# A change to a kernel

A Trainium2 kernel in raw Bass. Each change is traced through the code before it is run; then its result is given, and at the end why.

## The inputs

From the reference program:

~~~python
kernel_name = 'mk_gnn_resnorm_d2_gnn_r8_96c75d'
~~~

The reference program's inputs, by name, type and shape:

~~~text
x: float32 [12500, 64]
src: int32 [412500]
dst: int32 [412500]
edge_attr_2: float32 [412500, 2]
edge_attr_64: float32 [412500, 64]
L1_gnn_flux_Wh: float32 [3, 64, 64]
L1_gnn_flux_bh: float32 [3, 64]
L1_gnn_flux_Wo: float32 [64, 128]
L1_gnn_flux_bo: float32 [128]
L1_gnn_flux_ln_w: float32 [128]
L1_gnn_flux_ln_b: float32 [128]
L1_gnn_a_Wh: float32 [3, 64, 64]
L1_gnn_a_bh: float32 [3, 64]
L1_gnn_a_Wo: float32 [64, 64]
L1_gnn_a_bo: float32 [64]
L1_gnn_a_ln_w: float32 [64]
L1_gnn_a_ln_b: float32 [64]
~~~

## The kernel

This version passes the check below. Parts that the changes do not touch are left out, as marked.

~~~python
from contextlib import ExitStack, contextmanager
import concourse.bass as bass
import concourse.mybir as mybir
F32 = mybir.dt.float32
BF16 = mybir.dt.bfloat16
I32 = mybir.dt.int32
U8 = mybir.dt.uint8
FP8 = mybir.dt.float8e4
ALU = mybir.AluOpType
ACT = mybir.ActivationFunctionType
AX = mybir.AxisListType.X
P = 128
N = 12500
E = 412500
C = 64
K = 16
# ... lines 17 to 44 left out
JG = 14
# ... lines 46 to 50 left out
HE = 1024
TL = HE // P
HS = -(-E // HE)
SUB = HE // 2
SUBS = 2 * HS
# ... lines 56 to 60 left out
RB = 8
# ... lines 62 to 64 left out
DP = PAIRS - HQ
# ... lines 66 to 68 left out
PARTS = GC // GB
# ... lines 70 to 76 left out
DONE = (HS - RB - (HS - RB) % RB - DONE_LAG * RB) // RB
DONE_PEEL = RB + (HS - RB) % RB + DONE_LAG * RB
# ... lines 79 to 82 left out
class Chunk:
    def __init__(self, r, place, ring=NB):
        self.r, self.place, self.ring = r, place, ring
        self.c = r * ring + place
        self.b, self.b2 = place % ring, place % 2
        self.turn = r + place // ring
        self.turn2 = r * (ring // 2) + place // 2
        self.turn4 = r * (ring // 4) + place // 4
        self.fifth = r * (ring // 5) + place // 5
    def before(self):
        return Chunk(self.r, self.place - 1, self.ring)
    def back(self, k):
        return Chunk(self.r, self.place - k, self.ring)
def chunks(eng, body, total=CH, ring=NB, more=0):
    peel = ring + (total - ring) % ring + more * ring
    for c in range(peel):
        body(Chunk(0, c, ring))
    with eng.Fori(0, (total - peel) // ring) as r:
        for j in range(ring):
            body(Chunk(r, peel + j, ring))
# ... lines 103 to 122 left out
def build_program(nc, x, src, dst, nvec, fWh, fbh, fWo, fbo, flw, flb, aWh, abh, aWo, abo, alw, alb, out):
# ... lines 124 to 145 left out
    with top:
# ... lines 147 to 183 left out
        with nc.Else():
            nc.all_engine_barrier()
            with ExitStack() as ctx:
# ... lines 187 to 197 left out
                for layer, table in ((1, x), (2, X), (3, X)):
                    gcn_pass(nc, f"l{layer}", table, src_sb, keep, S, run_end)
                    node_sums(nc, f"n{layer}", S, X, run_end, carried, ident, goes_on, passes, ends_here,
# ... lines 201 to 370 left out
def find_nodes(nc, x, src, dst, nvec, XP, DST, SRC2, ET, NEAR16, BASE, BASE_F, src_f, node_ramp, rises, row_key, ident, ones,
               cnt, has, rcnt, end_idx, start_idx, beyond, src_at, near_at, slot_at, picked):
    with semaphores(nc) as sem_, ExitStack() as ctx:
# ... lines 374 to 391 left out
        base, base_i, after, gap = sb("base", [RR, 8]), sb("base_i", [RR, 8], I32), sb("after", [RR, 2], I32), sb("gap", [RR, 8])
# ... lines 393 to 420 left out
        def _(pool):
# ... lines 422 to 424 left out
            pool.iota(done_by[:, :], pattern=[[RB * HE, DONE]], base=(DONE_PEEL - RB) * HE, channel_multiplier=0,
# ... lines 426 to 692 left out
def gather_rows(pool, XP, src_at, rows, used, fetched, before, ahead=None):
# ... lines 694 to 704 left out
def first_layer(nc, SRC2, A, XP, XP2, parts, rcnt, cnt, ident, src_at, near_at, slot_at, picked, values):
    now, new = parts
    with semaphores(nc) as sem_, ExitStack() as ctx:
# ... lines 708 to 751 left out
        def _(sp):
# ... lines 753 to 768 left out
            for c in range(DP - 2, DP):
                store(Chunk(0, c, 2))
            sp.wait_ge(edge_made, HQ)
            sp.dma_start(XP2[:, 0:HQ * 6 * C], new[:, 0:2 * HQ, :].rearrange("p j c -> p (j c)")).then_inc(tabled, 16)
            for c in range(DP - 3, DP):
                table(Chunk(0, c, 2))
# ... lines 775 to 778 left out
        def _(dve):
# ... lines 780 to 788 left out
            def mean(o, sums, at):
                o.link(dve.tensor_reduce(xw[:, :, :], sums, AX, ALU.add))
# ... lines 791 to 832 left out
            trim(Chunk(0, 0, 2 * PARTS))
            chunks(dve, step, DP - 1, 2 * PARTS)
            step(Chunk(0, DP - 1, 2 * PARTS), False)
            for c in range(DP - 2, DP):
                finish(Chunk(0, c, 2 * PARTS))
        @block.tensor
        def _(pe):
# ... lines 840 to 844 left out
            def turn(h):
                pe.wait_ge(masked, h.c + 1)
                if not early(h, 1):
                    pe.wait_ge(slots_ready, h.c)
                for i in range(2):
                    mm = pe.matmul(turned_ps[:, i, :], picked[:, h.place % PICKS, :, :, i].rearrange("p j s -> p (j s)"),
                                   ident_bf[:, :], start=True, stop=True)
                mm.then_inc(turned, 1)
# ... lines 853 to 880 left out
            turn(Chunk(0, 0, 2 * PARTS))
            chunks(pe, step, DP - 1, 2 * PARTS)
            step(Chunk(0, DP - 1, 2 * PARTS), False)
            last = Chunk(0, DP - 1, 2 * PARTS)
# ... lines 885 to 887 left out
            for at in range(2 * J):
                dense(last, at // J, at % J)
        @block.scalar
        def _(act):
# ... lines 892 to 913 left out
            list_slots(Chunk(0, 0, 2))
            chunks(act, step, DP - 1, 2)
            step(Chunk(0, DP - 1, 2), False)
# ... lines 917 to 923 left out
def edge_sums(pe, b, sel, rows, edge_acc, sel_ready, fetched, edge_made, used, layer):
    m = b.place % PARTS
    pe.wait_ge(fetched[b.b2], 16 * 2 * GB * (layer * BLKS // 2 + b.turn2 + 1))
    pe.wait_ge(sel_ready, layer * BLKS + b.c + 1)
    if m == 0 and not early(b, 1):
        pe.wait_ge(edge_made, layer * HQ + b.fifth)
# ... lines 930 to 946 left out
        self.turn = h.r * ((2 * PARTS + 2) // RN) + place // RN
# ... lines 948 to 953 left out
def later_layers(nc, A, XP2, XP3, parts, rcnt, src_at, near_at, values, x, T5, Y3, eps_col, ident,
                 fWh, fbh, fWo, fbo, flw, flb, aWh):
    with semaphores(nc) as sem_, ExitStack() as ctx:
# ... lines 957 to 986 left out
        names = "squares rooted normed turned x_ready h_ready m_ready y_ready y_done o_ready o_used sq_ready var2 std_ready row_done y3_done x_copied"
# ... lines 988 to 997 left out
        def _(act):
# ... lines 999 to 1022 left out
            def node(it):
                act.wait_ge(sems["squares"], it.n + 1)
# ... lines 1025 to 1044 left out
        def _(sp):
            def load(h, layer):
                b = (h.b2 + layer) % 2
                if layer or not early(h, 2):
                    sp.wait_ge(summed, layer * DP + h.c - 1)
# ... lines 1050 to 1066 left out
            for c in range(DP - 4, DP):
                for it in items(Chunk(0, c, 2 * PARTS)):
# ... lines 1069 to 1072 left out
        def _(pe):
            def turn(it):
                pe.wait_ge(sems["normed"], it.n + 1)
                if from_item(it, 1):
                    pe.wait_ge(sems["x_ready"], it.n)
                pe.transpose(tp, xn[:, it.slot, :, :].rearrange("p j c -> p (j c)"), ident[:, :]).then_inc(sems["turned"], 1)
# ... lines 1079 to 1087 left out
            def last(it):
# ... lines 1089 to 1094 left out
            stages = (turn, first, lambda it: hidden(it, 1), lambda it: hidden(it, 2), last)
            def step(h, layer):
                b, now = (h.b2 + layer) % 2, parts[1 - layer]
                pe.wait_ge(brought[b], 16 * (layer * ((DP + 1 - b) // 2) + h.turn2 + 1))
                if not early(h, 2):
                    pe.wait_ge(made, layer * DP + h.c - 1)
                elif layer:
                    pe.wait_ge(made, layer * DP)
                    pe.wait_ge(edge_made, layer * HQ)
                pe.sem_inc(issued, 1)
                due = items(h.back(1)) if layer and not early(h, 1) else []
                for at in range(2 * J):
                    half, j = at // J, at % J
                    if at == J and not early(h, 1):
                        edge_sums(pe, h.back(1), sel, rows, edge_acc, sel_ready, fetched, edge_made, used, layer)
                    for it, begin in zip(due[::-1], (120, 20)):
                        if at >= begin and (at - begin) % 18 == 0 and (at - begin) // 18 < len(stages):
                            stages[(at - begin) // 18](it)
# ... lines 1113 to 1119 left out
            for it in items(Chunk(0, DP - 1, 2 * PARTS)):
                for run in stages:
                    run(it)
        @block.vector
        def _(dve):
# ... lines 1125 to 1133 left out
            def mean(o, sums, at, done):
                o.link(dve.tensor_reduce(xw[:, :, :], sums, AX, ALU.add))
# ... lines 1136 to 1150 left out
            for c in range(2):
                step(Chunk(0, c, 2 * PARTS))
# ... lines 1153 to 1168 left out
            for c in range(2, 2 * PARTS + 1):
                step(Chunk(0, c, 2 * PARTS))
            with dve.Fori(0, (DP - 1 - 2 * PARTS) // (2 * PARTS)) as r:
                for p in range(2 * PARTS):
                    step(Chunk(r, 2 * PARTS + 1 + p, 2 * PARTS))
# ... lines 1174 to 1205 left out
            def norm(it, sums, done):
# ... lines 1207 to 1210 left out
                oi.link(dve.tensor_reduce(xw[:, :, :], sums, AX, ALU.add))
# ... lines 1212 to 1214 left out
                def root():
                    dve.sem_inc(sems["squares"], 1)
# ... lines 1217 to 1219 left out
                layer_norm(oi, dve, own, square[:, :, :], stat[:, :], mean_col[:, :], eps_col, root, C)
# ... lines 1221 to 1239 left out
            nodes(Chunk(0, DP - 1, 2 * PARTS))
# ... lines 1241 to 1313 left out
                o.link(dve.tensor_copy(run_end[:, 0:C], carry[:, :]))
def mend(nc, sem_, ctx, tag, S, width, run_end, carried, ident, goes_on, passes, ends_here, lead_idx, mended):
    sem = lambda name: sem_(f"{tag}_m_{name}")
    sb = lambda name, shape, dt=F32: ctx.enter_context(nc.sbuf_tensor(f"{tag}_m_{name}", shape, dt))
    parts = [(lo, min(lo + P, width)) for lo in range(0, width, P)]
    n = len(parts)
    turned_ps = [ctx.enter_context(nc.psum_tensor(f"{tag}_m_turned{i}", [P, P], F32)) for i in range(n)]
    back_ps = [ctx.enter_context(nc.psum_tensor(f"{tag}_m_back{i}", [P, P], F32)) for i in range(n)]
    arriving = sb("arriving", [P, n, P])
    coming = sb("coming", [P, n, P])
    turned, swept, turned_back, order, set_ = (sem(s) for s in ("turned", "swept", "turned_back", "order", "set"))
    def pe_part(pe):
        for i, (lo, hi) in enumerate(parts):
            pe.transpose(turned_ps[i][0:hi - lo, :], run_end[:, lo:hi], ident[:, :]).then_inc(turned, 1)
        for i, (lo, hi) in enumerate(parts):
            w = hi - lo
            pe.wait_ge(swept, i + 1)
            pe.transpose(back_ps[i][:, 0:w], coming[0:w, i, :], ident[0:w, 0:w]).then_inc(turned_back, 1)
    def dve_part(dve):
        o = Chain(dve, order)
        for i, (lo, hi) in enumerate(parts):
            w = hi - lo
            dve.wait_ge(turned, i + 1)
            o.link(dve.memset(arriving[0:w, i, 0:1], 0.0))
            o.link(dve.tensor_tensor(arriving[0:w, i, 1:P], turned_ps[i][0:w, 0:P - 1], goes_on[0:w, 1:P], ALU.mult))
            o.link(dve.tensor_tensor_scan(coming[0:w, i, :], passes[0:w, :], arriving[0:w, i, :], 0.0, ALU.mult, ALU.add))
            dve.tensor_tensor(coming[0:w, i, :], coming[0:w, i, :], ends_here[0:w, :], ALU.mult).then_inc(swept, 1)
        for i, (lo, hi) in enumerate(parts):
            dve.wait_ge(turned_back, i + 1)
            dve.tensor_copy(carried[:, lo:hi], back_ps[i][:, 0:hi - lo]).then_inc(set_, 1)
    def pool_part(pool):
        pool.wait_ge(set_, n)
        pool.indirect_dma_start(S, bass.IndirectOffsetOnAxis(ap=lead_idx[:, 0:1], axis=0), carried[:, 0:width], None,
                                compute_op=ALU.add).then_inc(mended, 16)
        pool.wait_ge(mended, 16)
    return pe_part, dve_part, pool_part
def node_sums(nc, tag, S, X, run_end, carried, ident, goes_on, passes, ends_here, lead_idx, end_idx, rcnt):
    with semaphores(nc) as sem_, ExitStack() as ctx:
        sem = lambda name: sem_(f"{tag}_{name}")
        sb = lambda name, shape, dt=F32: ctx.enter_context(nc.sbuf_tensor(f"{tag}_{name}", shape, dt))
        sums = sb("sums", [P, J, C])
        mended, scaled, stored = sem("mended"), sem("scaled"), sem("stored")
        fetched = [sem(f"fetched{g}") for g in range(NG)]
        block = ctx.enter_context(nc.Block())
        pe_part, dve_part, pool_part = mend(nc, sem_, ctx, tag, S, C, run_end, carried, ident, goes_on,
                                            passes, ends_here, lead_idx, mended)
        @block.tensor
        def _(pe):
            pe_part(pe)
        @block.vector
        def _(dve):
            dve_part(dve)
            for g in range(NG):
                js = slice(g * JG, (g + 1) * JG)
                dve.wait_ge(fetched[g], 16 * JG)
                dve.tensor_tensor(sums[:, js, :], sums[:, js, :],
                                  rcnt[:, js].unsqueeze(2).broadcast_to([P, JG, C]), ALU.mult).then_inc(scaled, 1)
        @block.gpsimd
        def _(pool):
            pool_part(pool)
            for j in range(J):
                pool.indirect_dma_start(sums[:, j, :], None, S,
                                        bass.IndirectOffsetOnAxis(ap=end_idx[:, j:j + 1], axis=0))\
                    .then_inc(fetched[j // JG], 16)
        @block.sync
        def _(sp):
            for g in range(NG):
                sp.wait_ge(scaled, g + 1)
                sp.dma_start(X.rearrange("(j p) c -> p j c", p=P)[:, g * JG:(g + 1) * JG, :],
                             sums[:, g * JG:(g + 1) * JG, :]).then_inc(stored, 16)
            sp.wait_ge(stored, 16 * NG)
def layer_norm(o, dve, h, sq, stat, mean, eps_col, root, n):
    G = h.shape[1]
    wide = lambda col: col.unsqueeze(2).broadcast_to([P, G, n])
    o.link(dve.tensor_reduce(mean, h, AX, ALU.add))
    o.link(dve.tensor_scalar(mean, mean, 1.0 / n, None, ALU.mult))
    o.link(dve.tensor_tensor(h, h, wide(mean), ALU.subtract))
    o.link(dve.tensor_tensor(sq, h, h, ALU.mult))
    o.link(dve.tensor_reduce(stat, sq, AX, ALU.add))
    root()
# ... lines 1394 to 1401 stand in the diff
        sb = lambda name, shape, dt=F32: ctx.enter_context(nc.sbuf_tensor(f"edge_{name}", shape, dt))
        ps = lambda name, shape: ctx.enter_context(nc.psum_tensor(f"edge_{name}", shape, F32))
        rows = sb("rows", [P, RB, TL, W5])
        et = sb("et", [P, RB, 4, TL])
        near = sb("near", [WK, 4, HE], BF16)
        yd = sb("yd", [WK, 4, 2, 3 * C], BF16)
        sel_t = sb("sel_t", [WK, 2, HE], BF16)
        sel = sb("sel", [P, RB, 3, TL, NW])
        sel_r = sb("sel_r", [P, 2, TL, NW])
        yc = sb("yc", [P, 2, TL, C])
        hT = [sb(f"h{i}", [P, 2, 4 * P]) for i in range(3)]
        z, zx = sb("z", [P, 2, TL, W6]), sb("zx", [P, 2, TL, W6])
        sq = sb("sq", [P, TL, C])
        ssq = sb("ssq", [P, 2, TL])
        seg = sb("seg", [P, RB, W6])
        base_i = sb("base_i", [1, SUBS + 2], I32)
        base_f = sb("base_f", [P, SUBS + 2])
        gap = sb("gap", [P, SUBS])
        edge_of = sb("edge_of", [P, SUBS, 4])
        edge_now = sb("edge_now", [P, 2, 2, 4])
        in_quad = sb("in_quad", [P, 4])
        ramp = sb("ramp", [P, NW])
        thirds, part_id = sb("thirds", [P, NW]), sb("part_id", [P, 1])
        node_of = sb("node_of", [P, 1])
        W = sb("W", [P, 2, P])
        WO = sb("WO", [P, P])
        wo = sb("wo", [P, C])
        wmean = sb("wmean", [P, 1])
        bo = sb("bo", [P, C])
        bo_rest = sb("bo_rest", [P, C])
        bo_parts = sb("bo_parts", [P, 3, C], BF16)
        bo3 = sb("bo3", [P, TL, C], BF16)
        ones = sb("ones", [P, P], BF16)
        bh = sb("bh", [P, 3])
        node_sums, own = sb("node_sums", [P, 2, 4, W6]), sb("own", [P, 2, W5])
        res, mix, done_sq = sb("res", [P, 2, C]), sb("mix", [P, 2, C]), sb("done_sq", [P, 2, C])
        done_stat, done_mean, eps4_col = sb("done_stat", [P, 2]), sb("done_mean", [P, 2]), sb("eps4_col", [P, 1])
        alw_b, alb_b = sb("alw", [P, C]), sb("alb", [P, C])
        tp, zp = ps("tp", [P, 4 * P]), ps("zp", [P, TL, C])
        mp = [ps(f"mp{i}", [P, 4 * P]) for i in range(2)]
        seg_ps = [ps(f"seg{u}", [P, 512]) for u in range(2)]
        names = ("cleared loaded setup order_a order_b ramps issued y_made tp_made sel_made h0_made h1_made h2_made m1_made m2_made "
                 "zp_made z_made zp_used sq_made ssq_made std_made scaled seg_made seg_out stored padded storing base_in "
                 "done_in done_used done_squares done_rooted done_made done_out order_c")
        sems = {k: sem(k) for k in names.split()}
        ring = lambda name, n: [sem(f"{name}{b}") for b in range(n)]
        et_in, gathered = ring("et_in", RB), ring("gathered", RB)
        near_in, yd_in = ring("near_in", 4), ring("yd_in", 4)
        n_loaded = 16 * (2 * (2 + 3 + 1) + 4)
        block = ctx.enter_context(nc.Block())
        @block.sync
        def _(sp):
            L = sems["loaded"]
            sp.dma_start(base_i[:, :], BASE.rearrange("(o s) -> o s", o=1)[:, 0:SUBS + 2]).then_inc(sems["base_in"], 16)
            for c in range(AHEAD):
                sp.dma_start(et[:, c, :, :].rearrange("p f t -> p (f t)"),
                             ET[:, c % 4, c // 4 * 4 * TL:(c // 4 + 1) * 4 * TL]).then_inc(et_in[c], 16)
            sp.wait_ge(sems["cleared"], 3)
            for half in range(2):
                r = slice(C * half, C * half + C)
                for i in range(2):
                    sp.dma_start(W[r, i, r], aWh[i + 1, :, :]).then_inc(L, 16)
                for i in range(3):
                    sp.dma_start(bh[r, i:i + 1], abh[i, :].rearrange("(c o) -> c o", o=1)).then_inc(L, 16)
                sp.dma_start(wo[r, :], aWo).then_inc(L, 16)
            sp.dma_start(alw_b[:, :], alw.partition_broadcast(P)).then_inc(L, 16)
            sp.dma_start(alb_b[:, :], alb.partition_broadcast(P)).then_inc(L, 16)
            sp.dma_start(bo[:, :], abo.partition_broadcast(P)).then_inc(L, 16)
            sp.dma_start(base_f[:, :], BASE_F[0:SUBS + 2].partition_broadcast(P)).then_inc(L, 16)
            sp.wait_ge(sems["base_in"], 16)
            def base_of(s):
                return sp.value_load(base_i[0:1, bass.ds(s, 1)], min_val=0, max_val=N - 1)
            def store(h, u):
                sp.wait_ge(sems["seg_out"], 2 * h.c + u + 1)
                sp.sem_inc(sems["storing"], 1)
                if u == 0 and early(h, 1):
                    sp.wait_ge(sems["padded"], 16)
                else:
                    sp.wait_ge(sems["stored"], (2 * h.c + u) * 16)
                sp.sem_inc(sems["storing"], 1)
                sp.dma_start(ACC[bass.ds(base_of(2 * h.c + u), NW), :, :].rearrange("n k c -> k n c"),
                             seg[:, h.b % 4 * 2 + u, :]).then_inc(sems["stored"], 16)
            def step(h):
                if not early(h, BACK):
                    store(h.back(BACK), 0)
# ... lines 1487 to 1495 left out
                if not early(h, BACK):
                    store(h.back(BACK), 1)
                if not early(h, DONE_PEEL):
                    turn = (h.place - DONE_PEEL) % RB
                    if turn == 0:
                        sp.wait_ge(sems["stored"], (h.c - BACK) * 2 * 16)
# ... lines 1502 to 1506 left out
                        sp.dma_start(own[:, :, :], T5.rearrange("(j p) c -> p j c", p=P)[:, bass.ds(2 * h.r, 2), :]).then_inc(sems["done_in"], 16)
                    elif turn == 7:
                        sp.wait_ge(sems["done_made"], h.r + 1)
                        sp.sem_inc(sems["storing"], 1)
                        sp.dma_start(out[bass.ds(2 * P * h.r, 2 * P), :].rearrange("(j p) c -> p j c", p=P), res[:, :, :]).then_inc(sems["done_out"], 16)
            chunks(sp, step, HS, RB, DONE_LAG)
            for c in range(HS - BACK, HS):
                for u in range(2):
                    store(Chunk(0, c, RB), u)
            sp.wait_ge(sems["stored"], 2 * HS * 16)
            sp.wait_ge(sems["done_out"], DONE * 16 + 16)
        @block.gpsimd
        def _(pool):
            small = dict(allow_small_or_imprecise_dtypes=True)
            pool.iota(ramp[:, :], pattern=[[1, NW]], base=0, channel_multiplier=0, **small).then_inc(sems["ramps"], 1)
            pool.iota(thirds[:, :], pattern=[[3, NW]], base=3, channel_multiplier=0, **small).then_inc(sems["ramps"], 1)
            pool.iota(part_id[:, :], pattern=[[1, 1]], base=0, channel_multiplier=1, **small).then_inc(sems["ramps"], 1)
            pool.iota(in_quad[:, :], pattern=[[-NW, 4]], base=0, channel_multiplier=1, **small).then_inc(sems["ramps"], 1)
            def step(h):
                pool.wait_ge(et_in[h.b], 16 * (h.turn + 1))
                if not early(h, RB):
                    pool.wait_ge(sems["seg_made"], 2 * (h.c - RB + 1))
                pool.sem_inc(sems["issued"], 1)
                for t in range(TL):
                    pool.indirect_dma_start(rows[:, h.b, t, :], None, T5,
                                            bass.IndirectOffsetOnAxis(ap=et[:, h.b, 0, t:t + 1].bitcast(I32), axis=0))\
                        .then_inc(gathered[h.b], 16)
            chunks(pool, step, HS, RB)
        @block.tensor
        def _(pe):
            pe.wait_ge(sems["setup"], 1)
            def turn(h):
                pe.wait_ge(sems["y_made"], h.c + 1)
                pe.wait_ge(sems["sel_made"], h.c + 1)
                pe.wait_ge(yd_in[h.b % 4], 32 * (h.turn4 + 1))
                if not early(h, 1):
                    pe.wait_ge(sems["h0_made"], h.c)
                for pr in range(4):
                    to = tp[:, pr * P:(pr + 1) * P]
                    pe.matmul(to, yc[:, h.b % 2, 2 * pr:2 * pr + 2, :].rearrange("p t c -> p (t c)"), ident[:, :], is_transpose=True, start=True, stop=False)
                    for e in range(2):
                        t = 2 * pr + e
                        mm = pe.matmul(to, yd[:, h.b % 4, pr // 2, (1 - e) * C:(3 - e) * C], sel_t[:, h.b % 2, t * P:(t + 1) * P],
                                       start=False, stop=(e == 1))
                mm.then_inc(sems["tp_made"], 1)
            def layer(h, i):
                pe.wait_ge(sems[f"h{i - 1}_made"], h.c + 1)
                if not early(h, 1):
                    pe.wait_ge(sems[f"h{i}_made"], h.c)
                pe.matmul(mp[i - 1][:, :], W[:, i - 1, :], hT[i - 1][:, h.b % 2, :], start=True, stop=True)\
                    .then_inc(sems[f"m{i}_made"], 1)
            def last(h):
                pe.wait_ge(sems["h2_made"], h.c + 1)
                if not early(h, 1):
                    pe.wait_ge(sems["zp_used"], h.c)
                pe.matmul(zp[:, :, :].rearrange("p t c -> p (t c)"), ones[:, :], bo3[:, :, :].rearrange("p t c -> p (t c)"),
                          start=True, stop=False)
                for pr in range(4):
                    mm = pe.matmul(zp[:, 2 * pr:2 * pr + 2, :].rearrange("p t c -> p (t c)"), hT[2][:, h.b % 2, pr * P:(pr + 1) * P],
                                   WO[:, :], start=False, stop=(pr == 3))
                mm.then_inc(sems["zp_made"], 1)
            def sums(h):
                pe.wait_ge(sems["scaled"], h.c + 1)
                for u in range(2):
                    if not early(h, 1):
                        pe.wait_ge(sems["seg_out"], 2 * h.c + u - 1)
                    into = lambda q, w=W6: seg_ps[u][q * NW:(q + 1) * NW, 0:w]
                    for k in range(4):
                        t = 4 * u + k
                        row, first = rows[:, h.b, t, :], k == 0
                        pe.matmul(into(0), sel[:, h.b, 1, t, :], row[:, X_F0:X_F0 + W6], start=first, stop=False, tile_position=(0, 0))
                        pe.matmul(into(1), sel[:, h.b, 0, t, :], row[:, 0:W6], start=first, stop=False, tile_position=(0, NW))
                        pe.matmul(into(2), sel_r[:, h.b % 2, t, :], z[:, h.b % 2, t, :], start=first, stop=False, tile_position=(0, 2 * NW))
                        pe.matmul(into(3), sel_r[:, h.b % 2, t, :], zx[:, h.b % 2, t, :], start=first, stop=False, tile_position=(0, 3 * NW))
                        pe.matmul(into(0), sel[:, h.b, 2, t, :], row[:, X_F1:X_F1 + W6], start=False, stop=False, tile_position=(0, 0))
                    if u or not early(h, 1):
                        pe.wait_ge(sems["seg_out"], 2 * h.c + u)
                    before = seg[:, (h.b * 2 + u - 1) % RB, :]
                    for q in range(4):
                        mm = pe.matmul(seg_ps[u][q * NW:q * NW + 1, 0:W6], edge_now[:, h.b % 2, u, q:q + 1], before, start=False, stop=True,
# ... lines 1587 to 1602 stand in the diff
            act.dma_start(ACC[N:NP, :, :].rearrange("n k c -> n (k c)"),
                          seg[0:NP - N, 0:4, :].rearrange("p s c -> p (s c)")).then_inc(sems["padded"], 16)
            act.wait_ge(sems["padded"], 16)
            def take_y(h):
                act.wait_ge(gathered[h.b], 16 * TL * (h.turn + 1))
                if not early(h, 2):
                    act.wait_ge(sems["tp_made"], h.c - 1)
                act.activation(yc[:, h.b % 2, :, :], rows[:, h.b, :, X_Y:X_Y + C], ACT.Copy).then_inc(sems["y_made"], 1)
            def relu(h, i):
                act.wait_ge(sems["tp_made" if i == 0 else f"m{i}_made"], h.c + 1)
                if not early(h, 2):
                    act.wait_ge(sems["zp_made" if i == 2 else f"m{i + 1}_made"], h.c - 1)
                act.activation(hT[i][:, h.b % 2, :], (tp, mp[0], mp[1])[i][:, :], ACT.Relu, bias=bh[:, i:i + 1])\
                    .then_inc(sems[f"h{i}_made"], 1)
            def squares(h):
                act.wait_ge(sems["zp_made"], h.c + 1)
                if not early(h, 2):
                    act.wait_ge(sems["seg_made"], 2 * (h.c - 1))
                act.activation(z[:, h.b % 2, :, 0:C], zp[:, :, :], ACT.Copy).then_inc(sems["z_made"], 1)
                act.wait_ge(sems["z_made"], h.c + 1)
                if not early(h, 1):
                    act.wait_ge(sems["ssq_made"], h.c)
                act.activation(sq[:, :, :], z[:, h.b % 2, :, 0:C], ACT.Square).then_inc(sems["sq_made"], 1)
            def root(h):
                act.wait_ge(sems["ssq_made"], h.c + 1)
                act.activation(ssq[:, h.b % 2, :], ssq[:, h.b % 2, :], ACT.Sqrt, bias=eps_col[:, 0:1], scale=1.0 / C)\
                    .then_inc(sems["std_made"], 1)
            def take(h):
                for u in range(2):
                    act.wait_ge(sems["seg_made"], 2 * h.c + u + 1)
                    if not early(h, 4):
# ... lines 1634 to 1640 stand in the diff
                if not early(h, DONE_PEEL) and (h.place - DONE_PEEL) % RB == 5:
# ... lines 1642 to 1650 stand in the diff
        @block.vector
        def _(dve):
            o = Chain(dve, sems["order_a"])
            dve.memset(W[:, :, :], 0.0).then_inc(sems["cleared"], 1)
            dve.memset(WO[:, :], 0.0).then_inc(sems["cleared"], 1)
            dve.memset(yd[:, :, :, :], 0.0).then_inc(sems["cleared"], 1)
            for t in (z, zx):
                o.link(dve.memset(t[:, :, :, C:W6], 0.0))
            o.link(dve.memset(ones[:, :], 1.0))
            o.link(dve.memset(bo3[:, :, :], 0.0))
            o.link(dve.memset(edge_of[:, 0, :], 0.0))
            o.link(dve.memset(seg[:, :, :], 0.0))
            dve.wait_ge(sems["ramps"], 4)
            o.link(dve.tensor_scalar(thirds[:, :], thirds[:, :], part_id[:, 0:1], None, ALU.is_le))
            o.link(dve.tensor_reduce(node_of[:, :], thirds[:, :], AX, ALU.add))
            dve.wait_ge(sems["loaded"], n_loaded)
            o.link(dve.tensor_tensor(gap[:, :], base_f[:, 1:SUBS + 1], base_f[:, 0:SUBS], ALU.subtract))
            for q in range(4):
                o.link(dve.tensor_scalar(edge_of[:, 1:SUBS, q], gap[:, 0:SUBS - 1], in_quad[:, q:q + 1], None, ALU.is_equal))
            for t in (wo, bo):
                o.link(dve.tensor_reduce(wmean[:, :], t[:, :], AX, ALU.add))
                o.link(dve.tensor_scalar(wmean[:, :], wmean[:, :], 1.0 / C, None, ALU.mult))
                o.link(dve.tensor_scalar(t[:, :], t[:, :], wmean[:, 0:1], None, ALU.subtract))
            for half in range(2):
                r = slice(C * half, C * half + C)
                o.link(dve.tensor_copy(WO[r, r], wo[r, :]))
            split3(o, dve, bo[:, :], [bo_parts[:, i, :] for i in range(3)], bo_rest[:, :])
            for i in range(3):
                r = slice(NW * i, NW * i + 1)
                o.link(dve.tensor_copy(bo3[r, :, :], bo_parts[r, i, :].unsqueeze(1).broadcast_to([1, TL, C])))
            o.link(dve.memset(eps4_col[:, :], 4 * EPS))
            dve.sem_inc(sems["done_used"], 1)
            dve.sem_inc(sems["done_out"], 16)
            dve.sem_inc(sems["setup"], 1)
            base = o.n
            def spread(h):
                o.at(base + h.c)
                dve.wait_ge(near_in[h.b % 4], 16 * (h.turn4 + 1))
                if not early(h, 2):
                    dve.wait_ge(sems["tp_made"], h.c - 1)
                dve.tensor_scalar(sel_t[:, h.b % 2, :], near[:, h.b % 4, :], node_of[0:WK, 0:1], None, ALU.is_equal)
                dve.wait_ge(et_in[h.b], 16 * (h.turn + 1))
                if not early(h, RB):
                    dve.wait_ge(sems["seg_made"], 2 * (h.c - RB + 1))
                wide = lambda f: et[:, h.b, f, :].unsqueeze(2).broadcast_to([P, TL, NW])
                o.link(dve.tensor_tensor(sel[:, h.b, 0, :, :], ramp[:, :].unsqueeze(1).broadcast_to([P, TL, NW]), wide(1), ALU.is_equal))
                dve.tensor_tensor(sel[:, h.b, 1, :, :], sel[:, h.b, 0, :, :], wide(2), ALU.mult)
                dve.tensor_tensor(sel[:, h.b, 2, :, :], sel[:, h.b, 0, :, :], wide(3), ALU.mult).then_inc(sems["sel_made"], 1)
            ob = Chain(dve, sems["order_b"])
            def scale(h):
                ob.at(h.c)
                b = h.b % 2
                dve.wait_ge(sems["z_made"], h.c + 1)
                if not early(h, 2):
                    dve.wait_ge(sems["seg_made"], 2 * (h.c - 1))
                dve.tensor_tensor(zx[:, b, :, 0:C], zp[:, :, :], rows[:, h.b, :, 0:C], ALU.mult).then_inc(sems["zp_used"], 1)
                dve.tensor_copy(edge_now[:, b, :, :], edge_of[:, bass.ds(2 * h.c, 2), :])
                dve.wait_ge(sems["sq_made"], h.c + 1)
                dve.tensor_reduce(ssq[:, b, :], sq[:, :, :], AX, ALU.add).then_inc(sems["ssq_made"], 1)
                dve.wait_ge(sems["std_made"], h.c + 1)
                ob.link(dve.reciprocal(ssq[:, b, :], ssq[:, b, :]))
                dve.tensor_tensor(sel_r[:, b, :, :], sel[:, h.b, 0, :, :], ssq[:, b, :].unsqueeze(2).broadcast_to([P, TL, NW]), ALU.mult)\
                    .then_inc(sems["scaled"], 1)
            oc = Chain(dve, sems["order_c"])
            def done(h, turn):
                x1 = own[:, :, 0:C]
                wide = lambda col: col.broadcast_to([P, 2, C])
                each = lambda rw: rw.unsqueeze(1).broadcast_to([P, 2, C])
                own_cnt = cnt[:, bass.ds(2 * h.r, 2)].unsqueeze(2)
                if turn == 1:
                    oc.at(h.r * 20)
                    dve.wait_ge(sems["done_in"], 32 * h.r + 32)
                    dve.wait_ge(sems["done_out"], 16 * h.r + 16)
                    oc.link(dve.tensor_tensor(res[:, :, :], own[:, :, X_F0:X_F0 + C], wide(node_sums[:, :, 0, C:C + 1]), ALU.mult))
                    oc.link(dve.tensor_tensor(mix[:, :, :], own[:, :, X_F1:X_F1 + C], wide(node_sums[:, :, 0, C + 1:C + 2]), ALU.mult))
                    oc.link(dve.tensor_tensor(res[:, :, :], res[:, :, :], node_sums[:, :, 0, 0:C], ALU.add))
                    oc.link(dve.tensor_tensor(res[:, :, :], res[:, :, :], mix[:, :, :], ALU.add))
                elif turn == 2:
                    oc.link(dve.tensor_tensor(mix[:, :, :], x1, node_sums[:, :, 2, 0:C], ALU.mult))
                    oc.link(dve.tensor_tensor(mix[:, :, :], node_sums[:, :, 3, 0:C], mix[:, :, :], ALU.subtract))
# ... lines 1731 to 1753 left out
            def step(h):
                spread(h)
                if not early(h, LAG):
                    scale(h.back(LAG))
                if not early(h, DONE_PEEL):
                    done(h, (h.place - DONE_PEEL) % RB)
            chunks(dve, step, HS, RB, DONE_LAG)
            for c in range(HS - LAG, HS):
                scale(Chunk(0, c, RB))
def finish(nc, ACC, T5, out, cnt, alw, alb):
    JG, NG, J0 = JE, 2, 2 * DONE
    with semaphores(nc) as sem_, ExitStack() as ctx:
        sem = lambda name: sem_(f"end_{name}")
        sb = lambda name, shape, dt=F32: ctx.enter_context(nc.sbuf_tensor(f"end_{name}", shape, dt))
        sums = sb("sums", [P, 2, JG, 4, W6])
# ... lines 1769 to 1774 left out
        order, loaded, squares, rooted, used, done, stored = (
            sem(n) for n in ("order", "loaded", "squares", "rooted", "used", "done", "stored"))
# ... lines 1777 to 1779 left out
        def _(sp):
            sp.dma_start(alw_b[:, :], alw.partition_broadcast(P)).then_inc(loaded, 16)
            sp.dma_start(alb_b[:, :], alb.partition_broadcast(P)).then_inc(loaded, 16)
            for g in range(NG):
# ... lines 1784 to 1786 left out
                sp.dma_start(sums[:, g % 2, :, :, :].rearrange("p j k c -> p j (k c)"),
# ... lines 1788 to 1797 left out
        def _(act):
            for g in range(NG):
                act.wait_ge(squares, g + 1)
                act.activation(stat[:, :], stat[:, :], ACT.Sqrt, bias=eps4_col[:, 0:1], scale=1.0 / C).then_inc(rooted, 1)
        @block.vector
        def _(dve):
# ... lines 1804 to 1806 left out
            for g in range(NG):
                b, js = g % 2, slice(J0 + g * JG, J0 + (g + 1) * JG)
                dve.wait_ge(brought[b], 32 * (g // 2 + 1))
                sm, ow, h = sums[:, b, :, :, :], own[:, b, :, :], res[:, g * JG:(g + 1) * JG, :]
# ... lines 1811 to 1827 left out
                def root():
                    dve.sem_inc(squares, 1)
                    dve.wait_ge(rooted, g + 1)
                layer_norm(o, dve, h, sq[:, :, :], stat[:, :], mean[:, :], None, root, C)
                dve.sem_inc(done, 1)
def node_mlps(nc, x, x3, X1, T4, B, start_idx, eps_col, ident, fWh, fbh, fWo, fbo, flw, flb, aWh, alw, alb):
    PAD_J = -(-J // GP) * GP
    NGP = PAD_J // GP
    with semaphores(nc) as sem_, ExitStack() as ctx:
# ... lines 1837 to 1862 left out
        names = "cleared loaded order order2 rooted squares normed x_first x_rest turned x_ready h_ready m_ready y_ready o_ready sq_ready std_ready y_done o_used row_done x_stored var2"
# ... lines 1864 to 1895 left out
        def _(dve):
# ... lines 1897 to 1914 left out
            def norm(g):
# ... lines 1916 to 1922 left out
                def root():
                    dve.sem_inc(sems["squares"], 1)
                    dve.wait_ge(sems["rooted"], g + 1)
                layer_norm(o, dve, xr, scratch[:, 0:n, :], stat[:, 0:n], mean[:, 0:n], eps_col, root, C)
# ... lines 1927 to 1955 left out
        def _(act):
            def root(g):
                act.wait_ge(sems["squares"], g + 1)
                act.activation(stat[:, 0:real[g]], stat[:, 0:real[g]], ACT.Sqrt, bias=eps_col[:, 0:1], scale=1.0 / C)\
                    .then_inc(sems["rooted"], 1)
            root(0)
            for g in range(NGP):
# ... lines 1963 to 1969 left out
                if g + 1 < NGP:
                    root(g + 1)
# ... lines 1972 to 2017 left out
def flux_pass(nc, T4, B, NV, S4, src_sb, keep, first_dst, run_end, ident, eps_col, aWh, abh, aWo, abo):
    Q = K // 2
    H = K * C // 512
    with semaphores(nc) as sem_, ExitStack() as ctx:
# ... lines 2022 to 2040 left out
        run = sb("run", [P, 2, W4, K])
# ... lines 2042 to 2140 left out
        def _(act):
# ... lines 2142 to 2149 left out
            def turn_sums(h):
# ... lines 2151 to 2153 left out
                act.activation(row_out[:, h.b2, :, :], run[:, h.b2, :, :].rearrange("p c k -> p k c"), ACT.Copy)\
                    .then_inc(sems["turned_out"], 1)
            def layers(h):
# ... lines 2157 to 2183 left out
                act.activation(run[:, h.b2, 2 * C:W4, :].rearrange("p c k -> p k c"), nv[:, h.b, :, :], ACT.Copy)\
# ... lines 2185 to 2192 left out
            layers(Chunk(0, CH - 1))
            turn_sums(Chunk(0, CH - 1))
# ... lines 2195 to 2197 left out
        def _(dve):
# ... lines 2199 to 2238 left out
            def combine(h):
                ob.at(h.c * B_STEPS)
                by_edge = run[:, h.b2, :, :].rearrange("p c k -> p k c")
# ... lines 2242 to 2265 left out
                first = run[:, h.b2, :, 0]
                ob.link(dve.scalar_tensor_tensor(first, carry[:, :], kc[:, h.b, 0:1], first, ALU.mult, ALU.add))
                flat = run[:, h.b2, :, :].rearrange("p c k -> p (c k)")
                ob.link(dve.tensor_tensor_scan(flat, kw[:, h.b2, :, :].rearrange("p c k -> p (c k)"), flat,
                                               0.0, ALU.mult, ALU.add))
                dve.tensor_copy(carry[:, :], run[:, h.b2, :, K - 1]).then_inc(sems["summed"], 1)
# ... lines 2272 to 2276 left out
            combine(Chunk(0, CH - 1))
# ... lines 2278 to 2280 left out
def final(nc, S4, T4, X1, out, run_end, carried, ident, goes_on, passes, ends_here, lead_idx, end_idx,
          has, cnt, eps_col, alw, alb):
    with semaphores(nc) as sem_, ExitStack() as ctx:
        sem = lambda name: sem_(f"fin_{name}")
        sb = lambda name, shape, dt=F32: ctx.enter_context(nc.sbuf_tensor(f"fin_{name}", shape, dt))
        sums = sb("sums", [P, 2, JG, W4])
# ... lines 2287 to 2293 left out
        mended, order, loaded, squares, rooted, used, done, stored = (
            sem(n) for n in ("mended", "order", "loaded", "squares", "rooted", "used", "done", "stored"))
# ... lines 2296 to 2304 left out
        def _(pool):
            pool_part(pool)
            for g in range(NG):
                if g >= 2:
                    pool.wait_ge(used, g - 1)
                for jj in range(JG):
                    pool.indirect_dma_start(sums[:, g % 2, jj, :], None, S4,
# ... lines 2312 to 2328 left out
        def _(act):
            for g in range(NG):
                act.wait_ge(squares, g + 1)
                act.activation(stat[:, :], stat[:, :], ACT.Sqrt, bias=eps4_col[:, 0:1], scale=1.0 / C).then_inc(rooted, 1)
        @block.vector
        def _(dve):
# ... lines 2335 to 2338 left out
            for g in range(NG):
# ... lines 2340 to 2342 left out
                sm, ow, xg, h = sums[:, b, :, :], own[:, b, :, :], x1[:, b, :, :], res[:, js, :]
# ... lines 2344 to 2356 left out
                def root():
                    dve.sem_inc(squares, 1)
                    dve.wait_ge(rooted, g + 1)
                layer_norm(o, dve, h, sq[:, :, :], stat[:, :], mean[:, :], eps_col, root, C)
# ... lines 2361 to 2379 left out
~~~

## The check

Each version is built for the chip and then run in the instruction-level simulator with its race detector on. The run must end, and the outputs must be finite and agree with the reference within bounds. A version can fail by a data race, a semaphore race, a deadlock, NaN or inf, wrong values, a read of memory that it has not written, or a refusal by the build. The simulator fills memory that was never written with NaN and refuses most reads of bytes that still belong to an earlier tile. The race detector takes semaphore waits and drains, with what follows from them, as order. Queue order serves between TensorE's matmuls and transposes, except in the row-tile case below; on another engine it does not order a compute instruction's write after an earlier compute instruction's read, whatever the distance. It also counts as data races, when nothing orders them, two engines on one PSUM bank and 32-partition quadrant, reads included; two matmuls from different row tiles of one tiling mode into one bank and quadrant; and two Pool instructions in which different Q7 cores both read or both write the same 16 partitions, the cores being counted from each operand's start partition. A wait on an engine's compute instruction covers its earlier compute instructions. Most reads of SBUF or PSUM bytes last written under another tensor's name are refused, padding included.

## Change 1, to the kernel above

~~~diff
--- before.py
+++ after.py
@@ -1394,8 +1394,8 @@
     o.link(dve.reciprocal(stat, stat))
     o.link(dve.tensor_tensor(h, h, wide(stat), ALU.mult))
 def edge_pass(nc, T5, Y3, ET, NEAR16, BASE, BASE_F, ACC, ident, eps_col, aWh, abh, aWo, abo, cnt, alw, alb, out):
-    LAG = 5
-    BACK = 8
+    LAG = 1
+    BACK = 6
     AHEAD = 4
     with semaphores(nc) as sem_, ExitStack() as ctx:
         sem = lambda name: sem_(f"edge_{name}")
@@ -1587,16 +1587,13 @@
                                        tile_position=(0, q * NW))
                     mm.then_inc(sems["seg_made"], 1)
             def step(h):
-                turn(h)
                 for k, run in stages:
                     if not early(h, k):
                         run(h.back(k))
-            stages = ((1, lambda h: layer(h, 1)), (2, lambda h: layer(h, 2)), (3, last), (4, sums))
+            stages = ((0, turn), (2, sums), (0, lambda h: layer(h, 1)), (0, lambda h: layer(h, 2)), (0, last))
             chunks(pe, step, HS, RB)
-            for c in range(HS, HS + 4):
-                for k, run in stages:
-                    if c - k < HS:
-                        run(Chunk(0, c - k, RB))
+            for c in range(HS - 2, HS):
+                sums(Chunk(0, c, RB))
         @block.scalar
         def _(act):
             act.wait_ge(sems["setup"], 1)
@@ -1634,7 +1631,6 @@
                         act.wait_ge(sems["stored"], (2 * h.c + u - 7) * 16)
                     act.activation(seg[:, (h.b * 2 + u) % RB, :], seg_ps[u][:, 0:W6], ACT.Copy).then_inc(sems["seg_out"], 1)
             def step(h):
-                take_y(h)
                 for k, run in stages:
                     if not early(h, k):
                         run(h.back(k))
@@ -1642,9 +1638,9 @@
                     act.wait_ge(sems["done_squares"], h.r + 1)
                     act.activation(done_stat[:, :], done_stat[:, :], ACT.Sqrt, bias=eps4_col[:, 0:1], scale=1.0 / C)\
                         .then_inc(sems["done_rooted"], 1)
-            stages = ((1, lambda h: relu(h, 0)), (2, lambda h: relu(h, 1)), (3, lambda h: relu(h, 2)), (4, squares), (5, take), (4, root))
+            stages = ((0, take_y), (1, squares), (0, lambda h: relu(h, 0)), (2, take), (1, root), (0, lambda h: relu(h, 1)), (0, lambda h: relu(h, 2)))
             chunks(act, step, HS, RB, DONE_LAG)
-            for c in range(HS, HS + 5):
+            for c in range(HS, HS + 2):
                 for k, run in stages:
                     if c - k < HS:
                         run(Chunk(0, c - k, RB))
~~~

### Trace

1. Hunks in order.
 - Constants: `LAG` 5 to 1 (DVE `scale`), `BACK` 8 to 6 (SP `store`, and the `stored` wait at turn 0).
 - PE: `turn(h)` moves into `stages`. The lags become turn 0, sums 2 (second in order), layers and last 0. The tail is two `sums`. Touches `tp`, `mp`, `zp`, `seg_ps`.
 - ACT `step`: the separate `take_y` goes.
 - ACT stages: take_y 0, squares 1, relu0 0, take 2, root 1, relu1 0, relu2 0. The tail is two trips. Touches `yc`, `hT`, `z`, `sq`, `ssq`, `seg`.

2. Coverage of chunks.
 - PE: `sums` runs for h-2 from h=2 to HS-1, giving 0..HS-3. `for c in range(HS - 2, HS)` adds HS-2 and HS-1. Lag 0 stages cover 0..HS-1.
 - ACT tail: c=HS gives squares(HS-1), take(HS-2), root(HS-1). c=HS+1 gives take(HS-1) only. Lag 0 entries fail `c - k < HS`.
 - DVE adds scale(HS-1). SP adds both stores of HS-6..HS-1.
 - Each chunk runs once, in order, so every count such as `h.c + 1` still names its own chunk. The peel is at least RB=8, so place-6 and place-2 stay valid.

3. Is there a deadlock in the first trips?
 - h=0: ACT take_y(0), DVE spread(0), PE turn(0), ACT relu0(0), PE layer1, relu1, layer2, relu2, last(0) giving `zp_made` 1. DVE step 0 has no scale.
 - h=1: take_y(1), then squares(0) on `zp_made` 1. DVE does spread(1), then scale(0) after `z_made` 1 and `sq_made` 1, and waits `std_made` 1. PE turn(1) needs y 2, sel 2 and `h0_made` 1, all issued. relu0(1) follows, then root(0) on `ssq_made` 1. PE last(1) needs `zp_used` 1 from scale(0), which precedes the root wait.
 - h=2: PE turn(2), sums(0) on `scaled` 1. ACT is past squares(1) and relu0(2) before take(0), and those need only last(1), scale(0) and turn(2). These trips close.

4. Is there a cycle in steady state, say h=20?
 - squares(19) needs `zp_made` 20 (PE step 19), `seg_made` 36 (through sums(17), PE step 19) and `ssq_made` 19 (scale(18), DVE step 19).
 - PE sums(18) at u=1 waits `seg_out` 37, which is take(18) u=0. ACT reaches it after relu0(20), which needs turn(20), placed before sums(18) on PE.
 - take(18) precedes root(19), relu1(20) on ACT; sums(18) precedes layer1(20) on PE. Both queues therefore agree.
 - root(19) needs the reduce of scale(19), whose waits are `z_made` 20, `seg_made` 36 and `sq_made` 20, all issued earlier on ACT or PE. The compute loop has no cycle.

5. Does `take` starve for stores with the shorter `BACK`?
 - At ACT step 20, take(18) u=1 waits `stored` at (36+1-7)*16 = 30*16, so units 0..29, through chunk 14.
 - SP step 20 issues store(14,0), then loads, then store(14,1). They need `seg_out` 29 and 30, which come from take(14) at ACT step 18.
 - Lines 1487 to 1495, the loads, are left out. A `near`/`yd` ring of 4 at chunk 20 replaces chunk 16. That chunk's sums and turn fall at PE steps 18 and 16, so waits on such users would be met. Their exact text cannot be checked.

6. Is `seg` reused too early?
 - take(c,u) writes slot (2c+u)%8. The old unit 2c+u-8 has landed by the `stored` wait.
 - The PE read of it as `before`, by unit 2c+u-7, is covered by `seg_made` 2c+u+1. The next unit's `before` read waits `seg_out`. Closed by those two lines.

7. PSUM banks.
 - `tp`: turn(h+1) waits `h0_made` h+1, so relu0(h) has read it.
 - `mp`: layer waits `h{i}_made` >= h.
 - `zp`: `dve.wait_ge(sems["z_made"], h.c + 1)` puts the DVE read after the ACT copy, and last(h+1) waits `zp_used` h+1. The Trainium skill warns that even two engines reading one bank and quadrant collide; here the two reads are ordered.
 - `seg_ps[u]`: sums(c) waits `seg_out` 2c+u-1, the copy of (c-1,u); the `before` matmul follows `seg_out` 2c+u.

8. Two-slot SBUF buffers, where shorter lags bring reuse nearer.
 - `z`: squares(h) waits `seg_made` 2(h-1), so sums(h-2) has read it. That chain runs through `scaled` and `sq_made`, so ACT's own Square read is also past.
 - `zx`, `sel_r`, `edge_now`: scale(h) has the same wait.
 - `ssq`: its old reader, the `sel_r` multiply of scale(h-2), precedes `scaled` h-1, hence sums(h-2), hence that wait. A same-engine write after read thus has a semaphore path.
 - `sq`, single: Square waits `ssq_made` h.c.
 - `yc`, `sel_t`: wait `tp_made` h.c-1. `hT[i]`: waits the next product, h.c-1.

9. Does scale(h-1), one DVE step behind spread(h-1), read `sel` or `rows` too early?
 - `sel` field 0 is written by an `o.link`ed op with dependents right after it. The `sel_r` multiply also follows `std_made`, downstream of last(h-1) and turn(h-1), which waited `sel_made` h.
 - `rows` are ordered through `gathered`, then ACT, then `z_made`. PE's rows come through `y_made`.
 - Ring reuse of 8 waits `seg_made` 2(h-7). All hold without a distance argument.

10. The early finishing of nodes.
 - `done_by` starts at `(DONE_PEEL - RB) * HE`, so round r promises rows complete by chunk h.c-8. The new wait is `(h.c - 6) * 2 * 16`, stricter than before.
 - At that point stores through chunk h.c-6 are issued, and store(h.c-6,1) itself waited (2(h.c-6)+1)*16, so the wait is already met by serialised increments. No two stores can fill the count between them.
 - SP turn 7 blocks on `done_made` after its own stores of h-6, which is what ACT take(h-2) needs, so DVE step 7 can finish.

11. ACT at place 5 waits `done_squares` at the end of its step.
 - DVE step 5 needs scale(h-1), whose root lies earlier in the same ACT step. A count made in DVE turn 5 or before arrives.
 - A count made only in turn 6 would hang, since scale(h) needs the next ACT step. The lines for the later turns, 1731 to 1753, are left out; the visible part does not show it there.

12. Forecast. The riskiest new access is take(h-2) writing `seg` with the store only four chunks back; `act.wait_ge(sems["stored"], (2 * h.c + u - 7) * 16)` closes it, and SP's store(h-6) is issued in time. All other reuse has an explicit count independent of the lags. The remaining doubt is a hang through the unseen load waits or `done` turns. A pass is expected.

Verdict before the run: it passes the check (chance of passing: 86 in 100).

### Result

The version passed the check. It also gave the right result on a Trainium2 chip.

## Why change 1 passed

A near version deadlocked:

~~~text
DeadlockException: Deadlock detected!
simulate(): machine quiescent with 24 timeline(s) still parked — deadlock:
  Core 0: ACT waits for SP, SP waits for DVE, DVE waits for ACT.
  The program has branches, so an instruction said to be still to come may never run.
  Core 0: ACT is stuck at I-40109 (Activation, kernel.py:1632): edge_stored (Sem124) is 1120 and must be >= 1136. SP I-35509 (DMACopy, kernel.py:1482) adds 16 on each pass of its loop, and SP is stuck in that loop at I-36425; 31 more instructions would add to it.
  Core 0: SP is stuck at I-36425 (EventSemaphore, just before kernel.py:1511): edge_done_made (Sem132) 
~~~

From that version to this one:

~~~diff
--- before.py
+++ after.py
@@ -1396,5 +1396,5 @@
 def edge_pass(nc, T5, Y3, ET, NEAR16, BASE, BASE_F, ACC, ident, eps_col, aWh, abh, aWo, abo, cnt, alw, alb, out):
     LAG = 1
-    BACK = 8
+    BACK = 6
     AHEAD = 4
     with semaphores(nc) as sem_, ExitStack() as ctx:
~~~

It most easily breaks at SP's node turn 7, where `sp.wait_ge(sems["done_made"], h.r + 1)` holds later stores while ACT's `take` waits for old ones. The code decides: a wait cannot be met by a store queued behind it on the blocked engine.

In the near version, `BACK = 8`, ACT needs 1136 = 71*16. From `(2 * h.c + u - 7) * 16`, 2c+u = 78: take(39), u=0, in ACT step 41. SP has 1120 = 70 units, chunks 0 to 34; with BACK 8 that is step 42, and (42 - 3) % 8 = 7, as `DONE_PEEL` is 3 modulo 8. So unit 70 is still to come, behind the `done_made` wait. DVE likely sits in scale(40) of step 41, since root(40) follows take(39) on ACT; the printed message ends before naming DVE's instruction.

With `BACK = 6`, SP at step h has issued stores through chunk h-6, 2h-10 units, before turn 7. take(h-2), u=1, needs 2(h-2)+1-7 = 2h-10, exactly that many: 74 at step 42. So ACT reaches root(41) and DVE goes on.

The first kernel, with `BACK` 8, was protected by `(5, take)`: take(37), u=1, needs 68 units, below 70.

The trace in hindsight. Step 10 decided it: SP turn 7 blocks only after its stores of h-6, "which is what ACT take(h-2) needs". The count is equal, 2h-10 units on both sides.

Step 5 is false in "which come from take(14) at ACT step 18": take has lag 2, so take(14) runs in ACT step 16. Its finding stands, since that is earlier.

Step 5 on the loads and step 11 on the place of the `done_squares` count rested on left-out lines. The run ended, so neither hangs in this version. Step 10 also relied on the unprinted place of the `done_made` count.

To carry over. When pipeline lags are shortened, compare, at each wait that blocks a storing queue, the stores issued before it with the count the consumer's slot reuse needs before the blocking engine can be released.
